# A change to a kernel

A Trainium2 kernel in raw Bass. Each change is traced through the code before it is run; then its result is given, and at the end why.

## The inputs

From the reference program:

~~~python
kernel_name = 'mk_cond_seq_d2_seqx_r4_13ce27'
~~~

The reference program's inputs, by name, type and shape:

~~~text
x: float32 [16, 256, 256]
cond_1024: float32 [16, 256]
mask_BxSxSx11_ik0: int32 [16, 256, 256, 11]
L0_cond_W_self: float32 [256, 512]
L0_cond_b_self: float32 [256]
L0_cond_w_bias: float32 [11]
L0_cond_b_bias: float32 []
L0_cond_Wq: float32 [2, 256, 256]
L0_cond_bq: float32 [2, 256]
L0_cond_Wk: float32 [2, 256, 256]
L0_cond_bk: float32 [2, 256]
L0_cond_Wout: float32 [2, 16, 16, 256]
L0_cond_bout: float32 [2, 256]
L1_cond_mat_qkv_w: float32 [768, 256]
L1_cond_q_bias: float32 [256]
L1_cond_v_bias: float32 [256]
L1_cond_scale_mul: float32 [1, 16, 1, 1]
L1_cond_proj_w: float32 [256, 256]
L1_cond_proj_b: float32 [256]
L1_cond_ada_w: float32 [1536, 256]
L1_cond_ada_b: float32 [1536]
L1_cond_fc1_w: float32 [1024, 256]
L1_cond_fc1_b: float32 [1024]
L1_cond_fc2_w: float32 [256, 1024]
L1_cond_fc2_b: float32 [256]
~~~

## The kernel

This version passes the check below. Parts that the changes do not touch are left out, as marked.

~~~python
from contextlib import ExitStack
import concourse.bass as bass
from concourse import mybir
from concourse.alu_op_type import AluOpType as ALU
F32 = mybir.dt.float32
BF16 = mybir.dt.bfloat16
F32R = mybir.dt.float32r
I32 = mybir.dt.int32
ACT = mybir.ActivationFunctionType
AX_X = mybir.AxisListType.X
P = 128
B, N, F = 16, 256, 256
T = N // P
C2 = F // P
H, HD = 16, 16
HT = P // HD
M, L = 20, 11
G4 = 4 * M
DFF = 1024
NEG = -9000000000000000.0
LN_EPS = 1e-06
NORM_EPS2 = 1e-24
MAX_SCALE_MUL = 4.605170185988092
SEED = 1597463007.0
SLOT = 16
NSLOT = 6
KROWS = NSLOT * SLOT
HH = T * 2 * H
E2 = T * 2 * M
Q_PARTS = (0, 0, 0, 1, 1, 2)
K_PARTS = (0, 1, 2, 0, 1, 0)
def ge(eng, sem, value):
    if not isinstance(value, int) or value > 0:
        eng.wait_ge(sem, value)
def turns(turn, eng, stages, first=0, last=B):
    def peeled(i):
        turn(*(i - back if 0 <= i - back < B else None for back in range(stages)), i % 2)
# ... lines 38 to 44 left out
def loads(b, par):
    return (b - par) * 8 + 16
def following(f):
    return None if f is None or (isinstance(f, int) and f == B - 1) else f + 1
def build(nc, t):
    with ExitStack() as top:
        def alloc(scope, name, shape, dt=F32):
            return scope.enter_context(nc.sbuf_tensor(name, shape, dt))
        def sems(scope, *names):
            return [scope.enter_context(nc.semaphore(n)) for n in names]
        ps = top.enter_context(nc.psum_tensor("ps", [P, 8, 512], F32))
        x_res = alloc(top, "x_res", [P, B * T, F])
        ident = alloc(top, "ident", [P, P])
        ident_b = alloc(top, "ident_b", [P, P], BF16)
        ones = alloc(top, "ones", [P, P])
# ... lines 60 to 72 left out
        b_v = alloc(top, "b_v", [P, C2])
        b_proj = alloc(top, "b_proj", [P, C2])
        b_fc1 = alloc(top, "b_fc1", [P, DFF // P])
        b_fc2 = alloc(top, "b_fc2", [P, C2])
        head_scale = alloc(top, "head_scale", [P, H])
        place_offset = alloc(top, "place_offset", [HT, 2])
        late_weights, = sems(top, "late_weights")
        LATE = 9 * 16
        early = top.enter_context(ExitStack())
        stats = alloc(early, "stats", [P, T, 6])
        mean_var = alloc(early, "mean_var", [P, T, 2])
        var_eps = alloc(early, "var_eps", [P, T])
        rstd = alloc(early, "rstd", [P, T])
# ... lines 86 to 99 left out
        ones_b = alloc(early, "ones_b", [P, H * N * 2 // P], BF16)
        ada_in, = sems(top, "ada_in")
        xT_in, adj_in = (sems(top, f"{n}_even", f"{n}_odd") for n in ("xT_in", "adj_in"))
        with ExitStack() as graph:
# ... lines 104 to 110 left out
            b_label = alloc(graph, "b_label", [P, 1])
            q_cond = alloc(graph, "q_cond", [P, C2, B])
            k_all = alloc(graph, "k_all", [P, 2 * C2, B * M])
            v_all = alloc(graph, "v_all", [P, 2 * C2, B * M])
            b_ada = alloc(graph, "b_ada", [P, 6 * C2])
            silu = alloc(graph, "silu", [P, C2, B])
            xT = alloc(graph, "xT", [P, 2, C2, N])
            adj = alloc(graph, "adj", [P, 2, T * 2 * M * L], I32)
            with ExitStack() as setup:
                w_c = alloc(setup, "w_c", [P, C2, F])
                w_k = alloc(setup, "w_k", [P, 2, C2, F])
                w_o = alloc(setup, "w_o", [P, 2, C2, F])
                b_k = alloc(setup, "b_k", [P, 2, C2])
# ... lines 124 to 140 left out
                def _(sp):
                    sp.dma_start(condT[:], t["condT"].rearrange("(k p) b -> p k b", p=P)).then_inc(first_in, 16)
                    sp.dma_start(w_c[:], t["w_selfT"][F:2 * F, :].rearrange("(k p) n -> p k n", p=P)).then_inc(first_in, 16)
                    sp.dma_start(w_x[:], t["w_selfT"][0:F, :].rearrange("(k p) n -> p k n", p=P)).then_inc(first_in, 16)
                    for k in range(C2):
                        sp.dma_start(x20[:, k, :].rearrange("p (b m) -> p b m", m=M),
                                     t["xT"][k * P:(k + 1) * P, :].rearrange("p (b n) -> p b n", b=B)[:, :, 0:M]
                                     ).then_inc(first_in, 16)
                    sp.dma_start(w_k[:], t["w_kT"].rearrange("d (k p) n -> p d k n", p=P)).then_inc(kv_in, 16)
                    sp.dma_start(w_o[:], t["w_oT"].rearrange("d (k p) n -> p d k n", p=P)).then_inc(kv_in, 16)
                    sp.dma_start(w_q[:], t["w_qT"].rearrange("d (k p) n -> p d k n", p=P)).then_inc(kv_in, 16)
                    sp.dma_start(w_ada[:], t["w_adaT"].rearrange("(k p) n -> p k n", p=P)).then_inc(ada_in, 16)
                    sp.dma_start(xT[:, 0], t["xT"][:, 0:N].rearrange("(k p) n -> p k n", p=P)).then_inc(xT_in[0], 16)
                    sp.dma_start(adj[:, 0].rearrange("p (t e) -> p t e", t=T),
                                 t["adj"][0:N, :].rearrange("(t p) e -> p t e", p=P)).then_inc(adj_in[0], 16)
                    for dst, src in ((w_qkv, t["w_qkvT"]), (w_proj, t["w_projT"]), (w_fc1, t["w_fc1T"]),
                                     (w_fc2, t["w_fc2T"])):
                        sp.dma_start(dst[:], src.rearrange("(k p) n -> p k n", p=P)).then_inc(late_weights, 16)
                    for dst, src in ((b_v, t["b_v"]), (b_proj, t["b_proj"]), (b_fc1, t["b_fc1"]), (b_fc2, t["b_fc2"])):
                        sp.dma_start(dst[:], src).then_inc(late_weights, 16)
                    sp.wait_ge(kv_in, 48)
                    sp.wait_ge(small_in, 13 * 16)
                @block.gpsimd
                def _(pool):
                    nc.gpsimd.memset(ident[:], 0.0).then_inc(chain, 1)
                    nc.gpsimd.memset(head_of_row[:], 1.0).then_inc(chain, 1)
                    nc.gpsimd.memset(ones[:], 1.0).then_inc(consts_set, 1)
                    nc.gpsimd.memset(neg_half[:], -0.5).then_inc(consts_set, 1)
                    nc.gpsimd.memset(ln_eps[:], LN_EPS).then_inc(consts_set, 1)
                    nc.gpsimd.memset(zero[:], 0.0).then_inc(consts_set, 1)
                    nc.gpsimd.memset(ones_b[:], 1.0).then_inc(chain, 1)
                    nc.gpsimd.memset(three_halves[:], 1.5).then_inc(chain, 1)
                    pool.wait_ge(chain, 4)
                    nc.gpsimd.affine_select(out=ident[:], in_=ident[:], compare_op=ALU.not_equal, fill=1.0, base=0,
                                            pattern=[[-1, P]], channel_multiplier=1).then_inc(consts_set, 1)
                    nc.gpsimd.affine_select(out=head_of_row[:], in_=head_of_row[:], compare_op=ALU.is_ge, fill=0.0,
                                            base=0, pattern=[[-HD, HT]], channel_multiplier=1).then_inc(chain, 1)
                    pool.wait_ge(chain, 5)
                    nc.gpsimd.affine_select(out=head_of_row[:], in_=head_of_row[:], compare_op=ALU.is_ge, fill=0.0,
                                            base=HD - 1, pattern=[[HD, HT]], channel_multiplier=-1).then_inc(consts_set, 1)
                    pool.wait_ge(consts_set, 6)
                    nc.gpsimd.tensor_copy(ident_b[:], ident[:]).then_inc(consts_set, 1)
                    nc.gpsimd.tensor_scalar(row_head[:], head_of_row[:], 1.0 / 3.0, 0.0, ALU.mult, ALU.add).then_inc(consts_set, 1)
                @block.scalar
                def _(act):
                    for dst, src in ((b_self, t["b_self"]), (b_ada, t["b_ada"])):
                        act.dma_start(dst[:], src).then_inc(small_in, 16)
                    for dst, src in ((b_k, t["b_k"]), (b_q, t["b_q"]), (b_out, t["b_out"])):
                        act.dma_start(dst[:], src).then_inc(small_in, 16)
                    act.dma_start(w_label[:], t["w_label"].partition_broadcast(P)).then_inc(small_in, 16)
                    act.dma_start(b_label[:], t["b_label"].partition_broadcast(P)).then_inc(small_in, 16)
                    act.dma_start(scale_in[:], t["scale_mul"].partition_broadcast(P)).then_inc(small_in, 16)
                    act.dma_start(bias_qk[:, 0:F], t["b_qkv_q"].partition_broadcast(P)).then_inc(small_in, 16)
                    for e in range(2):
                        for i in range(2):
                            act.dma_start(place_offset[e::2, i:i + 1], t["scale_mul"][8 * e + 4 * i:8 * e + 4 * i + 4].unsqueeze(1)
                                          ).then_inc(small_in, 16)
                    act.wait_ge(first_in, 80)
                    nc.scalar.activation(exp_neg[:], condT[:], ACT.Exp, scale=-1.0).then_inc(exp_made, 1)
                    act.wait_ge(small_in, 13 * 16)
                    act.wait_ge(clamped, 1)
                    nc.scalar.activation(head_scale[:], scale_in[:], ACT.Exp).then_inc(exp_made, 1)
                    act.wait_ge(place_clamped, 1)
                    nc.scalar.activation(place_offset[:], place_offset[:], ACT.Exp).then_inc(place_exp, 1)
                    for c in range(2 * C2):
                        act.wait_ge(kv_mm, 2 * c + 1)
                        nc.scalar.activation(k_all[:, c, :], ps[:, 4, 0:B * M], ACT.Identity,
                                             bias=b_k[:, c // C2, c % C2:c % C2 + 1]).then_inc(kv_out, 1)
                        act.wait_ge(kv_mm, 2 * c + 2)
                        nc.scalar.activation(v_all[:, c, :], ps[:, 5, 0:B * M], ACT.Copy).then_inc(kv_out, 1)
                @block.vector
                def _(dve):
                    nc.vector.memset(bias_qk[:, F:2 * F], 0.0).then_inc(late_weights, 16)
                    dve.wait_ge(small_in, 13 * 16)
                    nc.vector.tensor_scalar(scale_in[:], scale_in[:], MAX_SCALE_MUL, None, ALU.min).then_inc(clamped, 1)
                    nc.vector.tensor_scalar(b_q[:], b_q[:], float(HD) ** -0.5, None, ALU.mult).then_inc(clamped, 1)
                    nc.vector.tensor_tensor(b_out_sum[:], b_out[:, 0, :], b_out[:, 1, :], ALU.add).then_inc(clamped, 1)
                    nc.vector.tensor_scalar(place_offset[:], place_offset[:], MAX_SCALE_MUL, None, ALU.min).then_inc(place_clamped, 1)
                    dve.wait_ge(exp_made, 1)
                    nc.vector.tensor_scalar(sig[:], exp_neg[:], 1.0, None, ALU.add).then_inc(sig_made, 1)
                    dve.wait_ge(sig_made, 1)
                    nc.vector.reciprocal(sig[:], sig[:]).then_inc(sig_made, 1)
                    dve.wait_ge(sig_made, 2)
                    nc.vector.tensor_tensor(silu[:], condT[:], sig[:], ALU.mult).then_inc(silu_made, 1)
                    dve.wait_ge(cond_mm, 1)
                    nc.vector.tensor_copy(q_cond[:], ps[:, 0, 0:C2 * B].rearrange("p (k b) -> p k b", b=B)).then_inc(cond_out, 1)
                    dve.wait_ge(sum20_mm, 1)
                    nc.vector.tensor_scalar(nz20[:], ps[:, 1, 0:B * M], 0.0, None, ALU.not_equal).then_inc(nz_made, 1)
                    dve.wait_ge(nz_made, 1)
                    dve.wait_ge(cond_out, 1)
                    for k in range(C2):
                        nc.vector.tensor_tensor(cond20[:, k, :].rearrange("p (b m) -> p b m", m=M),
                                                nz20[:].rearrange("p (b m) -> p b m", m=M),
                                                q_cond[:, k, :].unsqueeze(2).broadcast_to([P, B, M]), ALU.mult).then_inc(cond20_made, 1)
                    dve.wait_ge(cond20_made, C2)
                    dve.wait_ge(feat20_mm, 1)
                    for k in range(C2):
                        nc.vector.scalar_tensor_tensor(out=feat20[:, k, :], in0=ps[:, 2 + k, 0:B * M], scalar=b_self[:, k:k + 1],
                                                       in1=cond20[:, k, :], op0=ALU.add, op1=ALU.add).then_inc(feat20_made, 1)
                    dve.wait_ge(place_exp, 1)
                    nc.vector.tensor_scalar(place_offset[:], place_offset[:], -2.0 / 3.0, None, ALU.mult).then_inc(place_exp, 1)
                @block.tensor
                def _(pe):
                    pe.wait_ge(first_in, 80)
                    for f in range(C2):
                        for k in range(C2):
                            mm = nc.tensor.matmul(ps[:, 0, f * B:(f + 1) * B], w_c[:, k, f * P:(f + 1) * P], condT[:, k, :],
                                                  start=(k == 0), stop=(k == C2 - 1))
                    mm.then_inc(cond_mm, 1)
                    pe.wait_ge(consts_set, 7)
                    for k in range(C2):
                        mm = nc.tensor.matmul(ps[:, 1, 0:B * M], ones[:], x20[:, k, :], start=(k == 0), stop=(k == C2 - 1))
                    mm.then_inc(sum20_mm, 1)
                    for f in range(C2):
                        for k in range(C2):
                            mm = nc.tensor.matmul(ps[:, 2 + f, 0:B * M], w_x[:, k, f * P:(f + 1) * P], x20[:, k, :],
                                                  start=(k == 0), stop=(k == C2 - 1))
                    mm.then_inc(feat20_mm, 1)
                    pe.wait_ge(kv_in, 48)
                    pe.wait_ge(feat20_made, C2)
                    for c in range(2 * C2):
                        d, f = c // C2, c % C2
                        for bank, w in ((4, w_k), (5, w_o)):
                            ge(pe, kv_out, 2 * c + bank - 5)
                            for k in range(C2):
                                mm = nc.tensor.matmul(ps[:, bank, 0:B * M], w[:, d, k, f * P:(f + 1) * P], feat20[:, k, :],
                                                      start=(k == 0), stop=(k == C2 - 1))
                            mm.then_inc(kv_mm, 1)
            graph_buffers = allocate_graph(alloc, graph)
            g = dict(
                x_res=x_res, ident=ident, ones=ones, head_of_row=head_of_row, w_x=w_x, w_q=w_q, b_self=b_self, b_q=b_q,
                b_out_sum=b_out_sum, w_label=w_label, b_label=b_label, q_cond=q_cond, k_all=k_all, v_all=v_all, xT=xT, adj=adj, ada=ada,
                w_ada=w_ada, b_ada=b_ada, silu=silu, ada_in=ada_in, xT_in=xT_in, adj_in=adj_in, ident_b=ident_b, ones_b=ones_b,
                neg_half=neg_half, ln_eps=ln_eps, w_qkv=w_qkv, w_proj=w_proj, bias_qk=bias_qk, b_v=b_v, b_proj=b_proj,
                head_scale=head_scale, late_weights=late_weights, LATE=LATE, place_offset=place_offset, stats=stats,
                mean_var=mean_var, var_eps=var_eps, rstd=rstd, x_hat=x_hat, x1T=x1T, qk=qk, squares=squares, sum_sq=sum_sq,
                minus_half=minus_half, root=root, root_sq=root_sq, root_err=root_err, three_halves=three_halves,
# ... lines 278 to 280 left out
        stages(nc, top, early, attention, t, alloc, sems, ps, g, graph_buffers)
def halves(ps, bank):
    return ps[:, bank, :].rearrange("p (a n) -> p a n", a=2)
def allocate_graph(alloc, scope):
    x_in = alloc(scope, "x_in", [P, 2, T, F])
    weighted = alloc(scope, "weighted", [P, E2 * L])
    count = alloc(scope, "count", [P, E2])
    no_edge = alloc(scope, "no_edge", [P, E2])
    label_bias = alloc(scope, "label_bias", [P, E2])
    edge_bias = alloc(scope, "edge_bias", [P, 2, T, 2, M])
    nz = alloc(scope, "nz", [P, N])
    cond = alloc(scope, "cond", [P, C2, N])
    qT = alloc(scope, "qT", [P, 2, 2, C2, N])
    k_blocks = alloc(scope, "k_blocks", [P, 2, 2 * C2, HT, M])
    v_masked = alloc(scope, "v_masked", [P, 2 * C2, HT, M])
    v_blocks = alloc(scope, "v_blocks", [G4, 2, H // 2, 64])
    scores = alloc(scope, "scores", [P, 2, 2, T, H, M])
    row_max = alloc(scope, "row_max", [P, 2, T, H])
    total = alloc(scope, "row_sum", [P, 2, T, H])
    inverse = alloc(scope, "row_inverse", [P, 2, T, H])
    weightT = alloc(scope, "weightT", [G4, 2, T, 4, P])
    mixT = alloc(scope, "mixT", [P, C2, N])
    return (x_in, weighted, count, no_edge, label_bias, edge_bias, nz, cond, qT, k_blocks, v_masked, v_blocks, scores, row_max, total, inverse, weightT, mixT)
def norm_stats(nc, x_res, b, stats, stats_made):
    for tt in range(T):
        nc.vector.bn_stats(stats[:, tt, :], x_res[:, bass.ds(b * T + tt, 1), :].rearrange("p a f -> p (a f)")).then_inc(stats_made, 1)
def norm_moments(nc, stats, mean_var, mv_made):
    for tt in range(T):
        nc.vector.bn_aggr(mean_var[:, tt, :], stats[:, tt, :]).then_inc(mv_made, 1)
def norm_root(pool, nc, b, mean_var, g, var_eps, rstd, mv_made, eps_made, rstd_made):
    pool.wait_ge(mv_made, T * (b + 1))
    nc.gpsimd.tensor_tensor(var_eps[:], mean_var[:, :, 1], g["ln_eps"][:, 0:T], ALU.add).then_inc(eps_made, 1)
    pool.wait_ge(eps_made, b + 1)
    nc.gpsimd.tensor_tensor(rstd[:], var_eps[:], g["neg_half"][:, 0:T], ALU.pow).then_inc(rstd_made, 1)
def stages(nc, scope, early, attention, t, alloc, sems, ps, g, graph_buffers):
    x_res, ident, ones, head_of_row = g["x_res"], g["ident"], g["ones"], g["head_of_row"]
    w_x, w_q, b_self, b_q, b_out_sum = g["w_x"], g["w_q"], g["b_self"], g["b_q"], g["b_out_sum"]
    w_label, b_label, q_cond, k_all, v_all = g["w_label"], g["b_label"], g["q_cond"], g["k_all"], g["v_all"]
    xT, adj, xT_in, adj_in = g["xT"], g["adj"], g["xT_in"], g["adj_in"]
    ada, w_ada, b_ada, silu, ada_in = g["ada"], g["w_ada"], g["b_ada"], g["silu"], g["ada_in"]
    (x_in, weighted, count, no_edge, label_bias, edge_bias, nz, cond, qT, k_blocks, v_masked, v_blocks, scores, row_max, total, inverse, weightT, mixT) = graph_buffers
    ident_b, ones_b = g["ident_b"], g["ones_b"]
    w_qkv, w_proj, bias_qk = g["w_qkv"], g["w_proj"], g["bias_qk"]
    b_v, b_proj, head_scale = g["b_v"], g["b_proj"], g["head_scale"]
    place_offset, row_head, rest, parts = g["place_offset"], g["row_head"], g["rest"], g["parts"]
    stats, mean_var, var_eps, rstd, x_hat, x1T = g["stats"], g["mean_var"], g["var_eps"], g["rstd"], g["x_hat"], g["x1T"]
    qk, squares, sum_sq, minus_half, root = g["qk"], g["squares"], g["sum_sq"], g["minus_half"], g["root"]
    root_sq, root_err, three_halves = g["root_sq"], g["root_err"], g["three_halves"]
    qkn = squares
    x_arrived = sems(scope, "x_in_arrived_even", "x_in_arrived_odd")
    (sums_mm, nz_made, cond_made, feat_mm, feat_out, q_mm, q_out, kb_made, vm_made, vt_mm,
     vb_made, cnt_made, lab_w, lab_made, neg_made, edge_made, aff_mm, aff_out, edge_max, shifted, weight_exp,
     sum_made, rec_made, norm_made, wT_mm, wT_out, mix_mm, mixT_made, out_mm, x_made, ada_mm, ada_out) = sems(
        scope, "sums_mm", "nz_made_g", "cond_made", "feat_mm", "feat_out", "q_mm", "q_out",
        "kb_made", "vm_made", "vt_mm", "vb_made", "cnt_made", "lab_w", "lab_made", "neg_made", "edge_made",
        "aff_mm", "aff_out", "edge_max", "shifted", "weight_exp", "sum_made", "rec_made", "norm_made", "wT_mm", "wT_out",
        "mix_mm", "mixT_made", "out_mm", "x_made", "ada_mm", "ada_out")
    KP = (N + 2) // 3
    parts_dram = nc.dram_tensor("parts_dram", (2, HT, 3, HD, C2 * N), BF16, kind="Internal").ap()
    key_sums = alloc(attention, "key_sums", [P, C2 * KP])
# ... lines 341 to 358 left out
    DT = DFF // P
    PAIRS = B // 2
    TT = 2 * T
    W = 2 * N
    STEPS = PAIRS * DT
    LAG, FC1_BANKS, RAW, H_SLOTS = 2, 3, 3, 4
    LEAD = 2
    FC1, FC2_BANK, XT_BANK, OUT_BANK = (1, 4, 0), 2, 6, 5
    CHUNKS = 4
    FIRST_AT = (4, 6)
    OUT_AT = (2, 4)
    NORM_AT = 3
# ... lines 371 to 406 left out
    def half(x, h):
        return x[:, h * N:(h + 1) * N]
    def xt_bank(n, k):
        return XT_BANK + k if n else FC1[k]
    ADA_AT = (0, 1)
    MOMENTS_AT = (4, B - 1)
    def feat_at(b):
        return x_res[:, bass.ds(b * T, T), :]
    SLOTS = 10
    ROOT = 13
    ROOTS_ON_VECTOR = 2
    GROUPS = 8
    GROUPS_AT = ((), (0,), (1,), (2,), (3,), (4,), (5,), (6,), (7,), ())
    VALUES = (3, 4, 6, 9)
    QK_BANK, PV_BANK, SIDE, COLS = 2, 0, 5, 6
    ROW_BANKS = (4, 1)
    MAX_BANK = ROW_BANKS[1]
    def groups(b, s):
        return () if b is None else GROUPS_AT[s]
    def group_of(n):
        return n // 4, n // 2 % 2, n % 2
    @block.sync
    def _(sp):
        def graph_turn(f, b, c, par):
            if f is not None and not (isinstance(f, int) and f == 0):
                ge(sp, feat_mm, f - 1)
                sp.dma_start(xT[:, par], t["xT"][:, bass.ds(f * N, N)].rearrange("(k p) n -> p k n", p=P)).then_inc(xT_in[par], 16)
                ge(sp, lab_w, f - 1)
                ge(sp, cnt_made, f - 1)
                sp.dma_start(adj[:, par].rearrange("p (t e) -> p t e", t=T),
                             t["adj"][bass.ds(f * N, N), :].rearrange("(t p) e -> p t e", p=P)).then_inc(adj_in[par], 16)
            if b is not None:
                ge(sp, x_made, b - 1)
                sp.dma_start(x_in[:, 1 - par], t["x"][bass.ds(b * N, N), :].rearrange("(t p) f -> p t f", p=P)
                             ).then_inc(x_arrived[1 - par], 16)
        turns(graph_turn, sp, 3)
        def max_row(b, par, i):
            sp.wait_ge(m_out, 2 * b + i + 1)
            sp.dma_start(q_stack[KROWS:KROWS + 1, par, HT * i:HT * (i + 1)], neg_maxT[:, i, :]).then_inc(m_row_in[i], 16)
        def put_part(n, par, part, made):
            for w in range(2):
                sp.wait_ge(made, 2 * n + w + 1)
                sp.dma_start(parts_dram[w, :, part], parts[:, par, w, part]).then_inc(low_out if part == 2 else parts_out, 16)
        def rows(stack, par, at, n):
            return stack[at * SLOT:(at + n) * SLOT, par].rearrange("p (h c) n -> p h (c n)", c=C2)
        def whole(w, part, n):
            return parts_dram[w, :, part:part + n].rearrange("h a d x -> (a d) h x")
# ... lines 454 to 460 left out
        def get_low(n, par):
            sp.wait_ge(low_out, 2 * 16 * (n + 1))
            sp.dma_start(rows(q_stack, par, NSLOT - 1, 1), whole(0, 2, 1)).then_inc(stack_in, 16)
            sp.dma_start(rows(k_stack, par, 2, 1), whole(1, 2, 1)).then_inc(stack_in, 16)
# ... lines 465 to 483 left out
        turns(turn, sp, 4, first=1, last=B + 2)
# ... lines 485 to 488 left out
        for par in range(2):
# ... lines 490 to 493 left out
        def shift(b, par, d):
            pool.wait_ge(edge_max, 2 * b + d + 1)
            nc.gpsimd.tensor_tensor(scores[:, par, d], scores[:, par, d], row_max[:, d].unsqueeze(3).broadcast_to([P, T, H, M]),
                                    ALU.subtract).then_inc(shifted, 1)
        def normalise(b, par, d):
            pool.wait_ge(rec_made, 2 * b + d + 1)
            nc.gpsimd.tensor_tensor(scores[:, par, d], scores[:, par, d], inverse[:, d].unsqueeze(3).broadcast_to([P, T, H, M]),
                                    ALU.mult).then_inc(norm_made, 1)
        def graph_turn(f, b, c, par):
            if b is not None:
                shift(b, 1 - par, 0)
            if f is not None:
                ge(pool, aff_mm, 2 * (f - 1))
                for k in range(2 * C2):
                    nc.gpsimd.tensor_tensor(k_blocks[:, par, k], k_all[:, k, bass.ds(f * M, M)].unsqueeze(1).broadcast_to([P, HT, M]),
                                            own, ALU.mult).then_inc(kb_made, 1)
            if b is not None:
                shift(b, 1 - par, 1)
            if f is not None:
                ge(pool, vt_mm, 2 * f)
                for k in range(2 * C2):
                    nc.gpsimd.tensor_tensor(v_masked[:, k], v_all[:, k, bass.ds(f * M, M)].unsqueeze(1).broadcast_to([P, HT, M]),
                                            own, ALU.mult).then_inc(vm_made, 1)
            if isinstance(f, int) and f in MOMENTS_AT:
                norm_root(pool, nc, MOMENTS_AT.index(f), mean_var, g, var_eps, rstd, mv_made, eps_made, rstd_made)
            if b is not None:
                normalise(b, 1 - par, 0)
                normalise(b, 1 - par, 1)
        turns(graph_turn, pool, 3)
        def link(f, n, ins):
            ins.then_inc(root_step, 1)
            pool.wait_ge(root_step, f * ROOT + n)
# ... lines 526 to 539 left out
        def low_part(f, par, w):
            pool.wait_ge(mid_made, 2 * f + w + 1)
            nc.gpsimd.tensor_tensor(parts[:, par, w, 2, :], rest[:, w, :], parts[:, par, w, 1, :], ALU.subtract).then_inc(low_made, 1)
# ... lines 543 to 576 left out
        def ffn_root(n):
            pool.wait_ge(mv_made_f, TT * (n + 1))
            nc.gpsimd.tensor_tensor(var_eps_f[:], mean_var_f[:, :, 1], g["ln_eps"][:], ALU.add).then_inc(eps_made_f, 1)
            pool.wait_ge(eps_made_f, n + 1)
            nc.gpsimd.tensor_tensor(rstd_f[:], var_eps_f[:], g["neg_half"][:], ALU.pow).then_inc(rstd_made_f, 1)
# ... lines 582 to 609 left out
    def _(act):
        def exponentials(b, par, d):
            act.wait_ge(shifted, 2 * b + d + 1)
            nc.scalar.activation(scores[:, par, d], scores[:, par, d], ACT.Exp).then_inc(weight_exp, 1)
        def take_queries(f, par, d):
            act.wait_ge(q_mm, 2 * f + d + 1)
            for k in range(C2):
                nc.scalar.activation(qT[:, par, d, k, :], halves(ps, 2 + d)[:, k, :], ACT.Identity,
                                     bias=b_q[:, d, k:k + 1], scale=float(HD) ** -0.5).then_inc(q_out, 1)
        def take_weights(c, d):
            act.wait_ge(wT_mm, 2 * c + d + 1)
            ge(act, mix_mm, c)
            nc.scalar.activation(weightT[:, d], ps[0:G4, 6:8, :].rearrange("p t (c n) -> p t c n", c=4),
                                 ACT.Copy).then_inc(wT_out, 1)
        def take_values(b, par):
            act.wait_ge(vt_mm, 2 * b + 2)
            ge(act, mix_mm, b - 1)
            nc.scalar.activation(v_blocks[:, par], ps[0:G4, 0, :].rearrange("p (c v) -> p c v", v=64),
                                 ACT.Copy).then_inc(vb_made, 1)
        def graph_turn(f, b, c, par):
            if f is not None:
                act.wait_ge(nz_made, f + 1)
                ge(act, feat_out, f)
                for k in range(C2):
                    nc.scalar.activation(cond[:, k, :], nz[:], ACT.Identity, bias=b_self[:, k:k + 1],
                                         scale=q_cond[:, k, bass.ds(f, 1)]).then_inc(cond_made, 1)
            if c is not None:
                take_weights(c, 0)
                take_weights(c, 1)
            if f is not None:
                take_queries(f, par, 0)
            if b is not None:
                exponentials(b, 1 - par, 0)
                take_values(b, 1 - par)
                exponentials(b, 1 - par, 1)
            if f is not None:
                ge(act, aff_mm, 2 * (f - 1))
                take_queries(f, par, 1)
        turns(graph_turn, act, 3)
        def shift_scale(n, par, bank=SIDE):
            act.wait_ge(xt_mm, n + 1)
            ge(act, v_mm, n - 1)
            for k in range(C2):
                nc.scalar.activation(x1T[:, par, k, :], halves(ps, bank)[:, k, :], ACT.Identity,
                                     bias=ada[:, 4 * C2 + k, bass.ds(n, 1)],
                                     scale=ada[:, 2 * C2 + k, bass.ds(n, 1)]).then_inc(x1_out, 1)
        def square(f, tt):
            act.wait_ge(qk_out, T * f + tt + 1)
            ge(act, qkt_mm, 2 * f)
            nc.scalar.activation(squares[:, tt, :], qk[:, tt, :], ACT.Square).then_inc(sq_made, 1)
# ... lines 660 to 666 left out
        def take_maxima(b, i):
            act.wait_ge(m_mm, 2 * b + i + 1)
            ge(act, m_row_in[i], 16 * b)
            nc.scalar.activation(neg_maxT[:, i, :], ps[0:HT, MAX_BANK, 0:N // 2].bitcast(BF16), ACT.Identity,
                                 bias=place_offset[:, i:i + 1]).then_inc(m_out, 1)
        def probabilities(c, s):
            act.wait_ge(st_mm, 8 * c + s + 1)
            ge(act, pv_mm, 4 * c + s // 2 - 1)
            nc.scalar.activation(probsT[:, s % 4, :], ps[:, COLS:COLS + 2, :].rearrange("p a n -> p (a n)"),
                                 ACT.Exp).then_inc(exp_made, 1)
        def take_sums(c, i):
            act.wait_ge(pv_mm, 4 * c + 2 * i + 2)
            ge(act, otok_mm, c)
            nc.scalar.activation(o_sumsT[:, i, :], ps[:, PV_BANK, :], ACT.Copy).then_inc(os_out, 1)
        def add_bias_v(d):
            act.wait_ge(ot_mm, d + 1)
            ge(act, proj_mm, d)
            for k in range(C2):
                nc.scalar.activation(oT[:, k, :], halves(ps, SIDE)[:, k, :], ACT.Identity, bias=b_v[:, k:k + 1]).then_inc(ot_out, 1)
# ... lines 686 to 699 left out
        def mid(f, par):
            for w in range(2):
                act.wait_ge(rest_made, 2 * f + w + 1)
                nc.scalar.activation(parts[:, par, w, 1, :], rest[:, w, :], ACT.Copy).then_inc(mid_made, 1)
# ... lines 704 to 784 left out
    def _(dve):
        def moments(n):
            dve.wait_ge(x_made, n + 1)
            norm_stats(nc, x_res, n, stats, stats_made)
            dve.wait_ge(stats_made, T * (n + 1))
            norm_moments(nc, stats, mean_var, mv_made)
        def normalise(n):
            dve.wait_ge(rstd_made, n + 1)
            ge(dve, xt_mm, n)
            for tt in range(T):
                nc.vector.tensor_scalar(x_hat[:, tt, :], x_res[:, bass.ds(n * T + tt, 1), :].rearrange("p a f -> p (a f)"),
                                        mean_var[:, tt, 0:1], rstd[:, tt:tt + 1], ALU.subtract, ALU.mult).then_inc(xhat_made, 1)
        def graph_scores(b, par, d):
            dve.wait_ge(edge_made, b + 1)
            dve.wait_ge(aff_mm, 2 * b + d + 1)
            ge(dve, wT_mm, 2 * (b - 2) + d + 1)
            for tt in range(T):
                nc.vector.tensor_tensor(
                    scores[:, par, d, tt], ps[:, 4 + tt, 0:H * M].rearrange("p (h m) -> p h m", m=M),
                    edge_bias[:, par, tt, d, :].unsqueeze(1).broadcast_to([P, H, M]), ALU.add).then_inc(aff_out, 1)
            dve.wait_ge(aff_out, T * (2 * b + d + 1))
            nc.vector.tensor_reduce(row_max[:, d], scores[:, par, d], AX_X, ALU.max).then_inc(edge_max, 1)
        def nonzero(f):
            dve.wait_ge(sums_mm, f + 1)
            ge(dve, cond_made, C2 * f)
            nc.vector.tensor_scalar(nz[:], halves(ps, 4)[:, 0, :], 0.0, None, ALU.not_equal).then_inc(nz_made, 1)
        def features(f):
            dve.wait_ge(feat_mm, f + 1)
            dve.wait_ge(cond_made, C2 * (f + 1))
            nc.vector.tensor_tensor(feat_at(f), halves(ps, 1), cond[:], ALU.add).then_inc(feat_out, 1)
        def label_products(f, par):
            dve.wait_ge(adj_in[par], loads(f, par))
            edges = adj[:, par].rearrange("p (e l) -> p e l", l=L)
            nc.vector.tensor_reduce(count[:], edges, AX_X, ALU.add).then_inc(cnt_made, 1)
            nc.vector.tensor_tensor(weighted[:].rearrange("p (e l) -> p e l", l=L), edges,
                                    w_label[:].unsqueeze(1).broadcast_to([P, E2, L]), ALU.mult).then_inc(lab_w, 1)
        def label_sums(f, par):
            dve.wait_ge(cnt_made, f + 1)
            nc.vector.tensor_scalar(no_edge[:], count[:], 0.0, NEG, ALU.is_le, ALU.mult).then_inc(neg_made, 1)
            dve.wait_ge(lab_w, f + 1)
            nc.vector.tensor_reduce(label_bias[:], weighted[:].rearrange("p (e l) -> p e l", l=L), AX_X,
                                    ALU.add).then_inc(lab_made, 1)
        def edge_biases(f, par):
            dve.wait_ge(neg_made, f + 1)
            dve.wait_ge(lab_made, f + 1)
            nc.vector.scalar_tensor_tensor(out=edge_bias[:, par].rearrange("p t d m -> p (t d m)"), in0=label_bias[:],
                                           scalar=b_label[:, 0:1], in1=no_edge[:], op0=ALU.add, op1=ALU.add).then_inc(edge_made, 1)
        def sums(b, par, d):
            dve.wait_ge(weight_exp, 2 * b + d + 1)
            nc.vector.tensor_reduce(total[:, d], scores[:, par, d], AX_X, ALU.add).then_inc(sum_made, 1)
            dve.wait_ge(sum_made, 2 * b + d + 1)
            nc.vector.reciprocal(inverse[:, d], total[:, d]).then_inc(rec_made, 1)
# ... lines 837 to 842 left out
        def graph_residual(c, par):
            dve.wait_ge(out_mm, c + 1)
            dve.wait_ge(x_arrived[par], loads(c, par))
            dve.wait_ge(mixT_made, C2 * (c + 1))
            nc.vector.scalar_tensor_tensor(
                out=x_res[:, bass.ds(c * T, T), :].rearrange("p t f -> p (t f)"), in0=ps[:, 0, :], scalar=0.0,
                in1=x_in[:, par].rearrange("p t f -> p (t f)"), op0=ALU.max, op1=ALU.add).then_inc(x_made, 1)
        def take_ada(i):
            dve.wait_ge(ada_mm, i + 1)
            for j in range(3 * C2 * i, 3 * C2 * (i + 1)):
                scaled = 2 * C2 <= j < 4 * C2
                nc.vector.tensor_scalar(ada[:, j, :], ps[:, 6 + i, j * B:(j + 1) * B], b_ada[:, j:j + 1],
                                        1.0 if scaled else 0.0, ALU.add, ALU.add).then_inc(ada_out, 1)
        def graph_turn(f, b, c, par):
            if f is not None:
                nonzero(f)
                features(f)
            if b is not None:
                graph_scores(b, 1 - par, 0)
            if f is not None:
                label_products(f, par)
            if b is not None:
                graph_scores(b, 1 - par, 1)
            if isinstance(f, int) and f in MOMENTS_AT:
                moments(MOMENTS_AT.index(f))
            if c is not None:
                take_output(c)
            if b is not None:
                sums(b, 1 - par, 0)
            if f is not None:
                label_sums(f, par)
            if b is not None:
                sums(b, 1 - par, 1)
            if f is not None:
                edge_biases(f, par)
            if c is not None:
                graph_residual(c, par)
            if isinstance(f, int) and f == MOMENTS_AT[0]:
                normalise(0)
            if isinstance(f, int) and f in ADA_AT:
                take_ada(ADA_AT.index(f))
        turns(graph_turn, dve, 3)
        def take_qk(f, tt):
            dve.wait_ge(qk_mm, T * f + tt + 1)
            ge(dve, sq_made, T * f)
            nc.vector.tensor_tensor(qk[:, tt, :], ps[:, QK_BANK + tt, :], bias_qk[:], ALU.add).then_inc(qk_out, 1)
        def sum_squares(f, tt):
            dve.wait_ge(sq_made, T * f + tt + 1)
            nc.vector.tensor_reduce(sum_sq[:, tt * 2 * H:(tt + 1) * 2 * H], squares[:, tt].rearrange("p (h d) -> p h d", d=HD), AX_X,
                                    ALU.add).then_inc(ss_made, 1)
        def first_guess(f):
# ... lines 894 to 896 left out
            dve.wait_ge(seeded, 4 * f + 1)
            nc.vector.tensor_scalar(minus_half[:], sum_sq[:], -0.5, None, ALU.mult).then_inc(seeded, 1)
            ge(dve, qkn_made, f)
            nc.vector.tensor_scalar(root[0][:].bitcast(I32), sum_sq[:].bitcast(I32), 1, None, ALU.arith_shift_right).then_inc(seeded, 1)
# ... lines 901 to 949 left out
        def residual(d):
            dve.wait_ge(res_mm, d + 1)
            x = x_res[:, bass.ds(d * T, T), :].rearrange("p t f -> p (t f)")
            nc.vector.tensor_tensor(x, ps[:, SIDE, :], x, ALU.add).then_inc(res_made, 1)
# ... lines 954 to 995 left out
        def statistics(n):
            for tt in range(TT):
                nc.vector.bn_stats(stats_f[:, tt, :], x_res[:, n * TT + tt, :]).then_inc(stats_made_f, 1)
        def ffn_moments(n):
            dve.wait_ge(stats_made_f, TT * (n + 1))
            for tt in range(TT):
                nc.vector.bn_aggr(mean_var_f[:, tt, :], stats_f[:, tt, :]).then_inc(mv_made_f, 1)
# ... lines 1003 to 1074 left out
    def _(pe):
        def raw_scores(b, par, d):
            pe.wait_ge(q_out, 4 * b + 2 * d + 2)
            pe.wait_ge(kb_made, 2 * C2 * (b + 1))
            ge(pe, aff_out, T * (2 * b + d))
            if d == 0:
                pe.wait_ge(nz_made, B if following(b) is None else b + 2)
                pe.wait_ge(vm_made, 2 * C2 * (b + 1))
                if not isinstance(b, int) or b < B - 1:
                    ge(pe, x_made, b - 1)
            elif not isinstance(b, int) or b < B - 1:
                pe.wait_ge(vt_mm, 2 * b + 1)
            for tt in range(T):
                for k in range(C2):
                    mm = nc.tensor.matmul(ps[:, 4 + tt, k * HT * M:(k + 1) * HT * M], qT[:, par, d, k, tt * P:(tt + 1) * P],
                                          k_blocks[:, par, C2 * d + k].rearrange("p h m -> p (h m)"), start=True, stop=True)
            mm.then_inc(aff_mm, 1)
        def row_sums(f, par):
            pe.wait_ge(xT_in[par], loads(f, par))
            ge(pe, aff_out, 2 * T * (f - 1))
            for k in range(C2):
                mm = nc.tensor.matmul(halves(ps, 4)[:, 0, :], ones[:], xT[:, par, k, :], start=(k == 0), stop=(k == C2 - 1))
            mm.then_inc(sums_mm, 1)
        def features(f, par):
            ge(pe, mixT_made, C2 * (f - 2))
            for m in range(C2):
                for k in range(C2):
                    mm = nc.tensor.matmul(halves(ps, 1)[:, m, :], w_x[:, k, m * P:(m + 1) * P], xT[:, par, k, :],
                                          start=(k == 0), stop=(k == C2 - 1))
            mm.then_inc(feat_mm, 1)
        def queries(f, d):
            pe.wait_ge(feat_out, f + 1)
            ge(pe, q_out, 2 * C2 * f)
            for m in range(C2):
                for k in range(C2):
                    mm = nc.tensor.matmul(halves(ps, 2 + d)[:, m, :], w_q[:, d, k, m * P:(m + 1) * P], feat_at(f)[:, k, :],
                                          start=(k == 0), stop=(k == C2 - 1))
            mm.then_inc(q_mm, 1)
        def values_transposed(b, j):
            for k in range(2 * C2):
# ... lines 1115 to 1119 left out
        def modulations(i):
            if i == 0:
                pe.wait_ge(ada_in, 16)
            for j in range(3 * C2 * i, 3 * C2 * (i + 1)):
                for k in range(C2):
                    mm = nc.tensor.matmul(ps[:, 6 + i, j * B:(j + 1) * B], w_ada[:, k, j * P:(j + 1) * P], silu[:, k, :],
                                          start=(k == 0), stop=(k == C2 - 1))
            mm.then_inc(ada_mm, 1)
# ... lines 1128 to 1137 left out
        def graph_channels(c, par, fronts):
            pe.wait_ge(wT_out, 2 * c + 2)
            pe.wait_ge(feat_out, fronts)
            pe.wait_ge(vb_made, c + 1)
            for m in range(C2):
# ... lines 1143 to 1151 left out
                for k in range(C2):
                    mm = nc.tensor.transpose(ps[:, 0, (C2 * tt + k) * P:(C2 * tt + k + 1) * P], mixT[:, k, tt * P:(tt + 1) * P],
                                             ident[:])
            mm.then_inc(out_mm, 1)
        def graph_turn(f, b, c, par):
            if f is not None:
                row_sums(f, par)
                features(f, par)
            if isinstance(f, int) and f in ADA_AT:
                modulations(ADA_AT.index(f))
            if c is not None:
                weights_of(c, par, 0)
            if b is not None:
                raw_scores(b, 1 - par, 0)
                values_transposed(b, 0)
            if c is not None:
                weights_of(c, par, 1)
            if f is not None:
                queries(f, 0)
            if b is not None:
                raw_scores(b, 1 - par, 1)
                values_transposed(b, 1)
            if c is not None:
                graph_channels(c, par, B if f is None else f + 1)
            if f is not None:
                queries(f, 1)
            if c is not None:
                graph_tokens(c, B if b is None else b + 1)
# ... lines 1180 to 1332 left out
        PASSES = ((0, 0), (0, 1), (1, 0))
# ... lines 1334 to 1429 left out
def kernel(x, cond_1024, mask_BxSxSx11_ik0, L0_cond_W_self, L0_cond_b_self, L0_cond_w_bias, L0_cond_b_bias, L0_cond_Wq,
# ... lines 1431 to 1436 left out
    def columns(a):
        a = np.asarray(a)
        return np.moveaxis(a.reshape(*a.shape[:-1], a.shape[-1] // P, P), -1, 0)
# ... lines 1440 to 1456 left out
    for name, a in arrays.items():
        a = np.ascontiguousarray(a)
        sent[f"in_{name}"] = a
        tensors[name] = nc.dram_tensor(f"in_{name}", a.shape, mybir.dt.from_np(a.dtype), kind="ExternalInput").ap()
    tensors["out"] = nc.dram_tensor("out_x", (B * N, F), F32, kind="ExternalOutput").ap()
# ... lines 1462 to 1465 left out
~~~

## The check

Each version is built for the chip and then run in the instruction-level simulator with its race detector on. The run must end, and the outputs must be finite and agree with the reference within bounds. A version can fail by a data race, a semaphore race, a deadlock, NaN or inf, wrong values, a read of memory that it has not written, or a refusal by the build. The simulator fills memory that was never written with NaN and refuses most reads of bytes that still belong to an earlier tile.

## Change 1, to the kernel above

~~~diff
--- before.py
+++ after.py
@@ -76,7 +76,7 @@
         b_fc2 = alloc(top, "b_fc2", [P, C2])
         head_scale = alloc(top, "head_scale", [P, H])
         place_offset = alloc(top, "place_offset", [HT, 2])
-        late_weights, = sems(top, "late_weights")
+        ones_sq_set, late_weights = sems(top, "ones_sq_set", "late_weights")
         LATE = 9 * 16
         early = top.enter_context(ExitStack())
         stats = alloc(early, "stats", [P, T, 6])
@@ -114,6 +114,7 @@
             v_all = alloc(graph, "v_all", [P, 2 * C2, B * M])
             b_ada = alloc(graph, "b_ada", [P, 6 * C2])
             silu = alloc(graph, "silu", [P, C2, B])
+            ones_sq = alloc(graph, "ones_sq", [P, P], BF16)
             xT = alloc(graph, "xT", [P, 2, C2, N])
             adj = alloc(graph, "adj", [P, 2, T * 2 * M * L], I32)
             with ExitStack() as setup:
@@ -166,6 +167,7 @@
                     nc.gpsimd.memset(head_of_row[:], 1.0).then_inc(chain, 1)
                     nc.gpsimd.memset(ones[:], 1.0).then_inc(consts_set, 1)
                     nc.gpsimd.memset(neg_half[:], -0.5).then_inc(consts_set, 1)
+                    nc.gpsimd.memset(ones_sq[:], 1.0).then_inc(ones_sq_set, 1)
                     nc.gpsimd.memset(ln_eps[:], LN_EPS).then_inc(consts_set, 1)
                     nc.gpsimd.memset(zero[:], 0.0).then_inc(consts_set, 1)
                     nc.gpsimd.memset(ones_b[:], 1.0).then_inc(chain, 1)
@@ -268,6 +270,7 @@
                             mm.then_inc(kv_mm, 1)
             graph_buffers = allocate_graph(alloc, graph)
             g = dict(
+                ones_sq=ones_sq, ones_sq_set=ones_sq_set,
                 x_res=x_res, ident=ident, ones=ones, head_of_row=head_of_row, w_x=w_x, w_q=w_q, b_self=b_self, b_q=b_q,
                 b_out_sum=b_out_sum, w_label=w_label, b_label=b_label, q_cond=q_cond, k_all=k_all, v_all=v_all, xT=xT, adj=adj, ada=ada,
                 w_ada=w_ada, b_ada=b_ada, silu=silu, ada_in=ada_in, xT_in=xT_in, adj_in=adj_in, ident_b=ident_b, ones_b=ones_b,
@@ -288,7 +291,9 @@
     no_edge = alloc(scope, "no_edge", [P, E2])
     label_bias = alloc(scope, "label_bias", [P, E2])
     edge_bias = alloc(scope, "edge_bias", [P, 2, T, 2, M])
-    nz = alloc(scope, "nz", [P, N])
+    row_total = alloc(scope, "row_total", [P, T])
+    summed = alloc(scope, "summed", [P, F], BF16)
+    nz_diag = alloc(scope, "nz_diag", [P, T, P], BF16)
     cond = alloc(scope, "cond", [P, C2, N])
     qT = alloc(scope, "qT", [P, 2, 2, C2, N])
     k_blocks = alloc(scope, "k_blocks", [P, 2, 2 * C2, HT, M])
@@ -300,7 +305,7 @@
     inverse = alloc(scope, "row_inverse", [P, 2, T, H])
     weightT = alloc(scope, "weightT", [G4, 2, T, 4, P])
     mixT = alloc(scope, "mixT", [P, C2, N])
-    return (x_in, weighted, count, no_edge, label_bias, edge_bias, nz, cond, qT, k_blocks, v_masked, v_blocks, scores, row_max, total, inverse, weightT, mixT)
+    return (x_in, weighted, count, no_edge, label_bias, edge_bias, row_total, summed, nz_diag, cond, qT, k_blocks, v_masked, v_blocks, scores, row_max, total, inverse, weightT, mixT)
 def norm_stats(nc, x_res, b, stats, stats_made):
     for tt in range(T):
         nc.vector.bn_stats(stats[:, tt, :], x_res[:, bass.ds(b * T + tt, 1), :].rearrange("p a f -> p (a f)")).then_inc(stats_made, 1)
@@ -318,8 +323,8 @@
     w_label, b_label, q_cond, k_all, v_all = g["w_label"], g["b_label"], g["q_cond"], g["k_all"], g["v_all"]
     xT, adj, xT_in, adj_in = g["xT"], g["adj"], g["xT_in"], g["adj_in"]
     ada, w_ada, b_ada, silu, ada_in = g["ada"], g["w_ada"], g["b_ada"], g["silu"], g["ada_in"]
-    (x_in, weighted, count, no_edge, label_bias, edge_bias, nz, cond, qT, k_blocks, v_masked, v_blocks, scores, row_max, total, inverse, weightT, mixT) = graph_buffers
-    ident_b, ones_b = g["ident_b"], g["ones_b"]
+    (x_in, weighted, count, no_edge, label_bias, edge_bias, row_total, summed, nz_diag, cond, qT, k_blocks, v_masked, v_blocks, scores, row_max, total, inverse, weightT, mixT) = graph_buffers
+    ident_b, ones_b, ones_sq = g["ident_b"], g["ones_b"], g["ones_sq"]
     w_qkv, w_proj, bias_qk = g["w_qkv"], g["w_proj"], g["bias_qk"]
     b_v, b_proj, head_scale = g["b_v"], g["b_proj"], g["head_scale"]
     place_offset, row_head, rest, parts = g["place_offset"], g["row_head"], g["rest"], g["parts"]
@@ -328,10 +333,10 @@
     root_sq, root_err, three_halves = g["root_sq"], g["root_err"], g["three_halves"]
     qkn = squares
     x_arrived = sems(scope, "x_in_arrived_even", "x_in_arrived_odd")
-    (sums_mm, nz_made, cond_made, feat_mm, feat_out, q_mm, q_out, kb_made, vm_made, vt_mm,
+    (x_tokens_in, totals_made, diag_made, nz_mm, cond_made, feat_mm, feat_out, q_mm, q_out, kb_made, vm_made, vt_mm,
      vb_made, cnt_made, lab_w, lab_made, neg_made, edge_made, aff_mm, aff_out, edge_max, shifted, weight_exp,
      sum_made, rec_made, norm_made, wT_mm, wT_out, mix_mm, mixT_made, out_mm, x_made, ada_mm, ada_out) = sems(
-        scope, "sums_mm", "nz_made_g", "cond_made", "feat_mm", "feat_out", "q_mm", "q_out",
+        scope, "x_tokens_in", "totals_made", "diag_made", "nz_mm", "cond_made", "feat_mm", "feat_out", "q_mm", "q_out",
         "kb_made", "vm_made", "vt_mm", "vb_made", "cnt_made", "lab_w", "lab_made", "neg_made", "edge_made",
         "aff_mm", "aff_out", "edge_max", "shifted", "weight_exp", "sum_made", "rec_made", "norm_made", "wT_mm", "wT_out",
         "mix_mm", "mixT_made", "out_mm", "x_made", "ada_mm", "ada_out")
@@ -427,7 +432,13 @@
         return n // 4, n // 2 % 2, n % 2
     @block.sync
     def _(sp):
+        def x_tokens(n):
+            sp.dma_start(x_res[:, bass.ds(n * T, T), :], t["x"][bass.ds(n * N, N), :].rearrange("(t p) f -> p t f", p=P)
+                         ).then_inc(x_tokens_in, 16)
         def graph_turn(f, b, c, par):
+            if isinstance(f, int) and f == 0:
+                x_tokens(0)
+                x_tokens(1)
             if f is not None and not (isinstance(f, int) and f == 0):
                 ge(sp, feat_mm, f - 1)
                 sp.dma_start(xT[:, par], t["xT"][:, bass.ds(f * N, N)].rearrange("(k p) n -> p k n", p=P)).then_inc(xT_in[par], 16)
@@ -435,6 +446,8 @@
                 ge(sp, cnt_made, f - 1)
                 sp.dma_start(adj[:, par].rearrange("p (t e) -> p t e", t=T),
                              t["adj"][bass.ds(f * N, N), :].rearrange("(t p) e -> p t e", p=P)).then_inc(adj_in[par], 16)
+                if following(f) is not None:
+                    x_tokens(following(f))
             if b is not None:
                 ge(sp, x_made, b - 1)
                 sp.dma_start(x_in[:, 1 - par], t["x"][bass.ds(b * N, N), :].rearrange("(t p) f -> p t f", p=P)
@@ -626,13 +639,23 @@
             ge(act, mix_mm, b - 1)
             nc.scalar.activation(v_blocks[:, par], ps[0:G4, 0, :].rearrange("p (c v) -> p c v", v=64),
                                  ACT.Copy).then_inc(vb_made, 1)
+        def row_totals(n):
+            act.wait_ge(x_tokens_in, 16 * (n + 1))
+            ge(act, diag_made, n)
+            for tt in range(T):
+                nc.scalar.activation(summed[:], x_res[:, bass.ds(n * T + tt, 1), :].rearrange("p a f -> p (a f)"), ACT.Copy,
+                                     accum_out=row_total[:, tt:tt + 1]).then_inc(totals_made, 1)
         def graph_turn(f, b, c, par):
+            if isinstance(f, int) and f == 0:
+                row_totals(0)
             if f is not None:
-                act.wait_ge(nz_made, f + 1)
+                act.wait_ge(nz_mm, f + 1)
                 ge(act, feat_out, f)
                 for k in range(C2):
-                    nc.scalar.activation(cond[:, k, :], nz[:], ACT.Identity, bias=b_self[:, k:k + 1],
+                    nc.scalar.activation(cond[:, k, :], halves(ps, 4)[:, 0, :], ACT.Identity, bias=b_self[:, k:k + 1],
                                          scale=q_cond[:, k, bass.ds(f, 1)]).then_inc(cond_made, 1)
+            if following(f) is not None:
+                row_totals(following(f))
             if c is not None:
                 take_weights(c, 0)
                 take_weights(c, 1)
@@ -805,9 +828,11 @@
             dve.wait_ge(aff_out, T * (2 * b + d + 1))
             nc.vector.tensor_reduce(row_max[:, d], scores[:, par, d], AX_X, ALU.max).then_inc(edge_max, 1)
         def nonzero(f):
-            dve.wait_ge(sums_mm, f + 1)
-            ge(dve, cond_made, C2 * f)
-            nc.vector.tensor_scalar(nz[:], halves(ps, 4)[:, 0, :], 0.0, None, ALU.not_equal).then_inc(nz_made, 1)
+            dve.wait_ge(totals_made, T * (f + 1))
+            ge(dve, nz_mm, f)
+            nc.vector.scalar_tensor_tensor(out=nz_diag[:], in0=row_total[:].unsqueeze(2).broadcast_to([P, T, P]), scalar=0.0,
+                                           in1=ident_b[:].unsqueeze(1).broadcast_to([P, T, P]), op0=ALU.not_equal, op1=ALU.mult
+                                           ).then_inc(diag_made, 1)
         def features(f):
             dve.wait_ge(feat_mm, f + 1)
             dve.wait_ge(cond_made, C2 * (f + 1))
@@ -854,13 +879,16 @@
                 nc.vector.tensor_scalar(ada[:, j, :], ps[:, 6 + i, j * B:(j + 1) * B], b_ada[:, j:j + 1],
                                         1.0 if scaled else 0.0, ALU.add, ALU.add).then_inc(ada_out, 1)
         def graph_turn(f, b, c, par):
+            if isinstance(f, int) and f == 0:
+                nonzero(0)
             if f is not None:
-                nonzero(f)
                 features(f)
             if b is not None:
                 graph_scores(b, 1 - par, 0)
             if f is not None:
                 label_products(f, par)
+            if following(f) is not None:
+                nonzero(following(f))
             if b is not None:
                 graph_scores(b, 1 - par, 1)
             if isinstance(f, int) and f in MOMENTS_AT:
@@ -1078,7 +1106,7 @@
             pe.wait_ge(kb_made, 2 * C2 * (b + 1))
             ge(pe, aff_out, T * (2 * b + d))
             if d == 0:
-                pe.wait_ge(nz_made, B if following(b) is None else b + 2)
+                pe.wait_ge(cond_made, C2 * (B if following(b) is None else b + 2))
                 pe.wait_ge(vm_made, 2 * C2 * (b + 1))
                 if not isinstance(b, int) or b < B - 1:
                     ge(pe, x_made, b - 1)
@@ -1089,13 +1117,16 @@
                     mm = nc.tensor.matmul(ps[:, 4 + tt, k * HT * M:(k + 1) * HT * M], qT[:, par, d, k, tt * P:(tt + 1) * P],
                                           k_blocks[:, par, C2 * d + k].rearrange("p h m -> p (h m)"), start=True, stop=True)
             mm.then_inc(aff_mm, 1)
-        def row_sums(f, par):
+        def nonzero_rows(f):
+            pe.wait_ge(diag_made, f + 1)
+            ge(pe, aff_out, 2 * T * (f - 1))
+            if isinstance(f, int) and f == 0:
+                pe.wait_ge(g["ones_sq_set"], 1)
+            for tt in range(T):
+                mm = nc.tensor.matmul(halves(ps, 4)[:, 0, tt * P:(tt + 1) * P], ones_sq[:], nz_diag[:, tt, :], start=True, stop=True)
+            mm.then_inc(nz_mm, 1)
+        def features(f, par):
             pe.wait_ge(xT_in[par], loads(f, par))
-            ge(pe, aff_out, 2 * T * (f - 1))
-            for k in range(C2):
-                mm = nc.tensor.matmul(halves(ps, 4)[:, 0, :], ones[:], xT[:, par, k, :], start=(k == 0), stop=(k == C2 - 1))
-            mm.then_inc(sums_mm, 1)
-        def features(f, par):
             ge(pe, mixT_made, C2 * (f - 2))
             for m in range(C2):
                 for k in range(C2):
@@ -1155,7 +1186,7 @@
             mm.then_inc(out_mm, 1)
         def graph_turn(f, b, c, par):
             if f is not None:
-                row_sums(f, par)
+                nonzero_rows(f)
                 features(f, par)
             if isinstance(f, int) and f in ADA_AT:
                 modulations(ADA_AT.index(f))
~~~

### Trace

1. Hunks in order.
- Semaphore `ones_sq_set`; buffer `ones_sq` [P,P] BF16; a Pool memset on it; two entries in `g`.
- `nz` goes; `row_total` [P,T], `summed` [P,F] BF16 and `nz_diag` [P,T,P] BF16 come.
- `sums_mm` and `nz_made` go; `x_tokens_in`, `totals_made`, `diag_made`, `nz_mm` come.
- SP: `x_tokens(n)` loads x into slot n of `x_res`; 0 and 1 at turn 0, then f+1 at turn f.
- ACT: `row_totals` with `accum_out`; `cond` now reads PSUM bank 4.
- DVE: `nonzero` builds `nz_diag`, one turn ahead.
- PE: `raw_scores` waits on `cond_made`; `nonzero_rows` replaces `row_sums`; the `xT_in` wait moves to `features`.

2. Space. Out: `nz`, 1024 B per partition. In: 8 + 512 + 512 + 256 = 1288 B. The tensor sizes grow by 264 B; the total cannot be formed from the printed lines.

3. `ones_sq`. Memset increments its own semaphore by 1, and PE waits `g["ones_sq_set"], 1` at f=0. The Pool count `consts_set` 6 is still ones, neg_half, ln_eps, zero, ident, head_of_row. The added memset touches neither count. Closed by that PE wait.

4. Arithmetic of the new mask. `nz_diag[p,tt,j]` is (row_total[p,tt] != 0) * ident[p,j]. The matmul with all ones gives, at column tt*128+j, the flag of token tt*128+j, on all partitions. x is loaded as "(t p) f", so row p of tile tt is that token. Values 0 and 1 are exact in bf16. Both matmul operands are bf16 in SBUF, output is 256 fp32 columns in bank 4, and each 128-column piece has `start=True` with nothing left to accumulate. Values are right.

5. Does bank 4 get overwritten while ACT reads it for `cond`? `raw_scores(b, d=0)` in turn f=b+1 waits `cond_made` 2*(b+2) = 2*(f+1), which covers cond(f). For b=15 it waits 2*16=32, all of them. For `nonzero_rows(1)` the wait `aff_out, 0` is void, but PE has already passed `queries(0, 0)`, which waited `feat_out, 1`, and DVE `features(0)` waited `cond_made, 2`. For f=2, `aff_out` 4 covers both directions of b=0. No collision.

6. Loop of waits, middle turn f=5. DVE `nonzero(6)` waits `totals_made` 14 and `nz_mm` 6; PE gave nz_mm 6 at `nonzero_rows(5)`, first in the turn. ACT `row_totals(6)` follows cond(5) and waits `diag_made` 6, given by `nonzero(5)` in turn 4. PE `nonzero_rows(6)` then waits `diag_made` 7. ACT's cond(5) needs `feat_out` 5 from turn 4. No cycle. Last turn f=15: `following(15)` is None, so nothing asks for slot 16; the totals reach 2*16=32.

7. `x_res` slots. DMA n writes slot n, ACT reads it, DVE `features(n)` overwrites it. The overwrite waits `cond_made`, behind `nz_mm`, behind `diag_made`, behind `totals_made`. The chain orders the reader before the overwrite, provided that the reader's own wait really stands for DMA n.

8. `xT` reload. SP waits `feat_mm` f-1 and only `features` reads xT now. Its own wait `xT_in[par], loads(f, par)` was moved with it. Fine.

9. `row_total` reuse: ACT waits `diag_made` n before rewriting; DVE waits totals 2*(n+1). `nz_diag` reuse: DVE waits `nz_mm` f. Both closed. `summed` is written by successive activations with no wait between, and nobody reads it. The PSUM page calls ScalarE's queue strict FIFO; no stale value can reach a consumer.

10. Does `x_tokens_in` stand for DMA n? At turn 0 SP issues `x_tokens(0)` and `x_tokens(1)` back to back, each `.then_inc(x_tokens_in, 16)`. ACT waits `act.wait_ge(x_tokens_in, 16 * (n + 1))`, so 16 for n=0. At f=1 SP's guards are `feat_mm` 0, `lab_w` 0, `cnt_made` 0, all void through `ge`, so `x_tokens(2)` can also be issued. Up to three DMAs are in flight on one semaphore, and the possible increments are 48 against a wait for 16.

11. Could queue order close it? The Trainium skill, on the DMA page about queues and completion order, says completion is not FIFO per issuing engine. It also says that two in-flight DMAs sharing one semaphore can satisfy the earlier one's threshold with the later one's engine completions, and asks for one semaphore per in-flight slot. The wait for 16 can thus be met by DMA 1 wholly or in part while slot 0 is still landing. For n=1 the wait is 32, and DMA 2 may fill it in the same way.

12. Is any other wait between DMA 0 and DMA 1? The two calls are adjacent; SP has no wait there, and ACT waits on nothing else for x. The neighbours differ: `xT_in[par]`, `adj_in[par]` and `x_arrived[1 - par]` have two semaphores by parity, and the reload of a parity waits for a consumer of the previous load (`feat_mm`, `lab_w`, `x_made`). `first_in` 80 and `kv_in` 48 wait for the full totals. The new semaphore has neither property.

13. Middle turns: at f=5, `x_tokens(6)` follows `feat_mm` 4, i.e. features(3) done, which implies only that x_tokens(3) landed. DMAs 4, 5 and 6 may be outstanding together, so the ambiguity is not limited to the start.

14. The body of `turns` is left out; the int turn f=0 with its two adjacent issues does not depend on it.

15. Forecast. Values, bank 4, buffer reuse and waits between engines close. The one fault is the shared `x_tokens_in`: its first wait, for 16, can be met by increments of different DMAs. The same gap would let ACT read slot 0 early, a data race in consequence, but the ambiguous wait is met first. A semaphore race is expected.

Verdict before the run: it fails with a semaphore race (chance of passing: 17 in 100).

### Result

The version failed with a semaphore race.

~~~text
SemaphoreRace: Activation (I-1453) waits for semaphore $129 x_tokens_in >= 16, which can be met by SP (I-217) (incremented it to 16) and also by SP (I-221) (incremented it to 48): on hardware the wait may pass after either.
~~~

## Trying a fix

Step 10 found it. The wait by Activation (I-1453) for `x_tokens_in >= 16` is `row_totals(0)`; SP (I-217) reached 16 and SP (I-221) reached 48. Parity alone leaves `x_tokens(f + 1)` unordered against `row_totals(f - 1)`, so SP must also wait for `totals_made` `T * f`.

~~~diff
--- before.py
+++ after.py
@@ -334,8 +334,9 @@
     qkn = squares
     x_arrived = sems(scope, "x_in_arrived_even", "x_in_arrived_odd")
-    (x_tokens_in, totals_made, diag_made, nz_mm, cond_made, feat_mm, feat_out, q_mm, q_out, kb_made, vm_made, vt_mm,
+    x_tokens_in = sems(scope, "x_tokens_in_even", "x_tokens_in_odd")
+    (totals_made, diag_made, nz_mm, cond_made, feat_mm, feat_out, q_mm, q_out, kb_made, vm_made, vt_mm,
      vb_made, cnt_made, lab_w, lab_made, neg_made, edge_made, aff_mm, aff_out, edge_max, shifted, weight_exp,
      sum_made, rec_made, norm_made, wT_mm, wT_out, mix_mm, mixT_made, out_mm, x_made, ada_mm, ada_out) = sems(
-        scope, "x_tokens_in", "totals_made", "diag_made", "nz_mm", "cond_made", "feat_mm", "feat_out", "q_mm", "q_out",
+        scope, "totals_made", "diag_made", "nz_mm", "cond_made", "feat_mm", "feat_out", "q_mm", "q_out",
         "kb_made", "vm_made", "vt_mm", "vb_made", "cnt_made", "lab_w", "lab_made", "neg_made", "edge_made",
         "aff_mm", "aff_out", "edge_max", "shifted", "weight_exp", "sum_made", "rec_made", "norm_made", "wT_mm", "wT_out",
@@ -433,11 +434,11 @@
     @block.sync
     def _(sp):
-        def x_tokens(n):
+        def x_tokens(n, par):
             sp.dma_start(x_res[:, bass.ds(n * T, T), :], t["x"][bass.ds(n * N, N), :].rearrange("(t p) f -> p t f", p=P)
-                         ).then_inc(x_tokens_in, 16)
+                         ).then_inc(x_tokens_in[par], 16)
         def graph_turn(f, b, c, par):
             if isinstance(f, int) and f == 0:
-                x_tokens(0)
-                x_tokens(1)
+                x_tokens(0, 0)
+                x_tokens(1, 1)
             if f is not None and not (isinstance(f, int) and f == 0):
                 ge(sp, feat_mm, f - 1)
@@ -448,5 +449,6 @@
                              t["adj"][bass.ds(f * N, N), :].rearrange("(t p) e -> p t e", p=P)).then_inc(adj_in[par], 16)
                 if following(f) is not None:
-                    x_tokens(following(f))
+                    ge(sp, totals_made, T * f)
+                    x_tokens(following(f), 1 - par)
             if b is not None:
                 ge(sp, x_made, b - 1)
@@ -640,6 +642,6 @@
             nc.scalar.activation(v_blocks[:, par], ps[0:G4, 0, :].rearrange("p (c v) -> p c v", v=64),
                                  ACT.Copy).then_inc(vb_made, 1)
-        def row_totals(n):
-            act.wait_ge(x_tokens_in, 16 * (n + 1))
+        def row_totals(n, par):
+            act.wait_ge(x_tokens_in[par], loads(n, par))
             ge(act, diag_made, n)
             for tt in range(T):
@@ -648,5 +650,5 @@
         def graph_turn(f, b, c, par):
             if isinstance(f, int) and f == 0:
-                row_totals(0)
+                row_totals(0, 0)
             if f is not None:
                 act.wait_ge(nz_mm, f + 1)
@@ -656,5 +658,5 @@
                                          scale=q_cond[:, k, bass.ds(f, 1)]).then_inc(cond_made, 1)
             if following(f) is not None:
-                row_totals(following(f))
+                row_totals(following(f), 1 - par)
             if c is not None:
                 take_weights(c, 0)
~~~

DMAs 0 and 1 now count apart. `x_tokens(2)` needs `totals_made` 2, so it follows the ACT wait for DMA 0; later loads repeat this. Each `row_totals(f - 1)` needs only loads issued by turn f-2, so the new SP wait closes no cycle. One more semaphore is used. A remaining risk is a fault hidden so far, such as the two unguarded writes of `summed` or the space total, but both look mild. Chance of passing: 83 in 100.

The patched version failed with a data race.

~~~text
RaceCondition: Single-core race (core 0)
WRITE(summed) without proper synchronization with prior op WRITE(summed) which is Activation instruction #25, but this WRITE is only synchronized with Activation instructions through #24.
Prior Instruction I-1461 : ACT Activation wait:S[x_tokens_in_even]>=16 out=[dt.bfloat16@summed_set:[[256, 128], [1, 256]], dt.float32@row_total_set:[[2, 128], [1, 1]]] in=[dt.float32@x_res_set:[[8192, 128], [1, 256]], 0, 1, 0] func=ActivationFunctionType.Copy  update:S[totals_made]++1
Current Instruction I-1462 : ACT Activation out=[dt.bfloat16@summed_set:[[256, 128], [1, 256]], dt.float32@row_total_set+1:[[2, 128], [1, 1]]] in=[dt.float32@x_res_set+256:[[8192, 128], [1, 256]], 0, 1, 0] func=ActivationFunctionType.Copy  update:S[totals_made]++1
~~~

### A second try, on top of the first

The semaphore race is gone: I-1461 now waits on `x_tokens_in_even` and runs. The first cause was right; a second fault that it hid now shows. For n=0, `row_totals` issues two activations, both with output `summed[:]`. I-1461 (tt=0, ACT instruction #25) writes it and raises `totals_made` to 1; I-1462 (tt=1) writes the same 256 bf16 elements with no wait, synchronized only through #24. Change 1 brought this in with `summed`. Step 9 closed it by queue order, but the check wants a wait on completion even where nobody reads the output. Between two calls, `ge(act, diag_made, n)` already covers both earlier writes. Within one call the repair needs a wait for `T * n + tt` before each activation. It takes no space, whereas a `T`-deep `summed` would add 512 B per partition.

~~~diff
--- before.py
+++ after.py
@@ -646,4 +646,5 @@
             ge(act, diag_made, n)
             for tt in range(T):
+                ge(act, totals_made, T * n + tt)
                 nc.scalar.activation(summed[:], x_res[:, bass.ds(n * T + tt, 1), :].rearrange("p a f -> p (a f)"), ACT.Copy,
                                      accum_out=row_total[:, tt:tt + 1]).then_inc(totals_made, 1)
~~~

Before tt=1 ACT now waits `totals_made` 2n+1, which only the tt=0 activation supplies; before tt=0 the count 2n is already implied by `diag_made`. ACT waits only on its own earlier completions, so there is no cycle, and the next increment follows the wait, so the count is unambiguous. The DVE and SP thresholds stay the same. What remains is a fault later in the run that the first two stops hid; the other new buffers have waits on both sides. Chance of passing: 87 in 100.

The patched version passed the check.

The run confirms that both stops are gone; the patched version was not run on a chip. The parity pair with SP's `totals_made` wait cures the shared count, and the prefetch stays. ACT's wait between its two `summed` writes only satisfies the check: nobody reads `summed`, so no value would be wrong without it. "Parity alone leaves" holds only for turns 1 to 3: from turn 4 SP's earlier `x_made` wait already orders it. "Needs only loads issued by turn f-2" is not exact: for f=1, load 0 is issued in turn 0, and `row_totals(f - 1)` also waits for `diag_made`; the new SP wait still closes no cycle. "Both look mild" was wrong about `summed`. No hunk of the first try was tested alone.

## Why change 1 failed

Where loads each add 16 to one semaphore, an increment that a wait for a count did not count must be ordered after the wait or after the increments that the wait counted. At f=1 SP's guards `feat_mm`, `lab_w` and `cnt_made` are all for 0, so `ge` emits no wait and a third load can follow the two of turn 0. Before the change the row sums read `xT`, whose semaphores go by parity and whose reload waits for `feat_mm`.

The second rule concerns data: the check asks for a wait on completion or an explicit drain between two ScalarE writes of the same bytes, even if nobody reads them. `nz` had such an order through `cond_made`; `summed` had none between its two activations.

A chip would be exposed to the first fault. The Trainium skill's DMA page says that engines finish independently and that two DMAs in flight on one semaphore can satisfy the earlier wait while its data is still landing. `row_totals` could then sum stale bytes of `x_res`. That harm is not run.

The trace in hindsight. The forecast was right. Steps 10 to 12 decided it.

Step 13 is incomplete. `feat_mm` 4 stands behind a wait for 64, which increments of later loads can help fill. The step also omits SP's `ge(sp, x_made, b - 1)`: in turn 4 it is 2, reached in DVE's turn 3 after `nonzero(4)`, hence after the wait for 80.

Step 15's "The one fault" is false as well: the second run stopped at the two writes of `summed`. Step 9 saw that they have no wait between them and let queue order close it. Its point that no stale value reaches a consumer holds, since nobody reads `summed`, but the check refuses the pair all the same. The patched version waits between them and passes.

The early read of slot 0 is the first fault's consequence, absent from the patched version.

To carry over. When a change prefetches DMAs ahead on one semaphore and waits for each load by its own count instead of for the full total, evaluate the issuing queue's guards for the first turns, where `ge` drops zero waits, and check that each next load on that semaphore is issued only after the wait for the previous one has passed, or at least after the previous load has completed. Check also that a scratch output that ScalarE writes twice in a row has a wait, direct or through another engine, or an explicit drain between the writes, even if nobody reads it.
